# A change to a kernel

A Trainium2 kernel in raw Bass. Each change is traced through the code before it is run; then its result is given, and at the end why.

## The inputs

From the reference program:

~~~python
kernel_name = 'mk_flamingo_gated_d4_seqx_r8_39d388'
~~~

The reference program's inputs, by name, type and shape:

~~~text
x: float32 [32, 64, 128]
ctx_768: float32 [32, 64, 96]
g_xattn: float32 [4]
g_ffn: float32 [4]
L0_xattn_Wq: float32 [128, 128]
L0_xattn_bq: float32 [128]
L0_xattn_Wk: float32 [96, 128]
L0_xattn_bk: float32 [128]
L0_xattn_Wv: float32 [96, 128]
L0_xattn_bv: float32 [128]
L0_ffn_w_gate: float32 [512, 128]
L0_ffn_w_up: float32 [512, 128]
L0_ffn_w_down: float32 [128, 512]
L1_xattn_ln1_g: float32 [128]
L1_xattn_ln1_b: float32 [128]
L1_xattn_ln2_g: float32 [96]
L1_xattn_ln2_b: float32 [96]
L1_xattn_Wq: float32 [128, 128]
L1_xattn_bq: float32 [128]
L1_xattn_Wk: float32 [96, 128]
L1_xattn_bk: float32 [128]
L1_xattn_Wv: float32 [96, 128]
L1_xattn_bv: float32 [128]
L1_xattn_Wo: float32 [128, 128]
L1_xattn_bo: float32 [128]
L1_ffn_gate_w: float32 [16, 128]
L1_ffn_w1: float32 [16, 128, 128]
L1_ffn_w2: float32 [16, 128, 128]
L1_ffn_shared_gu: float32 [256, 128]
L1_ffn_shared_down: float32 [128, 128]
L2_xattn_Wq: float32 [128, 128]
L2_xattn_Wk: float32 [96, 128]
L2_xattn_Wv: float32 [96, 128]
L2_xattn_Wo: float32 [128, 128]
L2_xattn_bo: float32 [128]
L2_ffn_w_gate: float32 [128, 8]
L2_ffn_w1: float32 [8, 128, 256]
L2_ffn_w3: float32 [8, 128, 256]
L2_ffn_w2: float32 [8, 256, 128]
L3_xattn_w_q: float32 [128, 128]
L3_xattn_b_q: float32 [128]
L3_xattn_w_k: float32 [96, 128]
L3_xattn_b_k: float32 [128]
L3_xattn_w_v: float32 [96, 128]
L3_xattn_b_v: float32 [128]
L3_xattn_w_o: float32 [128, 128]
L3_xattn_b_o: float32 [128]
L3_ffn_Wg: float32 [8, 128]
L3_ffn_W1: float32 [8, 352, 128]
L3_ffn_W2: float32 [8, 352, 128]
L3_ffn_W3: float32 [8, 128, 352]
~~~

## The kernel

This version passes the check below. Parts that the changes do not touch are left out, as marked.

~~~python
from contextlib import ExitStack
import numpy as np
import concourse.bass as bass
from concourse import mybir
F32 = mybir.dt.float32
BF16 = mybir.dt.bfloat16
F32R = mybir.dt.float32r
U32 = mybir.dt.uint32
I32 = mybir.dt.int32
ALU = mybir.AluOpType
ACT = mybir.ActivationFunctionType
AX = mybir.AxisListType
P = 128
SEQS, LEN, DIM = 32, 64, 128
CTX = 96
TILES = SEQS * LEN // P
EPS = 1e-5
# ... lines 18 to 41 left out
class Tile:
    def __init__(self, pair, r, least_pair):
        self.t = pair * 2 + r
        self.par = r % 2
        self.half = pair + r // 2
        self.least = least_pair * 2 + r
def tile_steps(eng, body, depth):
    def steps(pair, least, ends):
        for r in range(2):
            def at(d, r=r):
                tile = Tile(pair, r - d, least)
                if ends and not 0 <= tile.t < TILES:
                    return None
                return tile
            body(at)
    for pair in range((TILES + depth + 1) // 2):
        steps(pair, pair, True)
def build(nc, a, out):
    with ExitStack() as ctx:
        def sb(name, shape, dt=F32):
            return ctx.enter_context(nc.sbuf_tensor(name, shape, dt))
        def sem(name):
            return ctx.enter_context(nc.semaphore(name))
        x = sb("x", [P, TILES, DIM])
        const = sb("const", [P, C_END])
        ident = const[:, C_IDENT:C_HEAD]
        head_mask = const[:, C_HEAD:C_VALUE]
        value_mask = const[:, C_VALUE:C_VALUE + 64].rearrange("p (m c) -> p m c", m=2)
        half_mask = value_mask[:, 0, 0:16]
        seq_mask = const[:, C_SEQ:C_IOTA]
        iota = const[:, C_IOTA:C_ABOVE]
        above = const[:, C_ABOVE:C_ROW]
        row_number = const[:, C_ROW:C_SPILL]
        spill_row = const[:, C_SPILL:C_END]
        ident16 = sb("ident16", [P, P], BF16)
        ones = sb("ones", [P, P])
        gates = sb("gates", [P, 8])
        att_w = sb("att_w", [P, 4, 4, P])
        att_col = sb("att_col", [P, 4, 2])
        att_row = sb("att_row", [1, 4, 2, P])
        ln_col = sb("ln_col", [P, 4])
        ctx_nat = sb("ctx_nat", [P, 2, P])
        ctx_norm = sb("ctx_norm", [P, 2, P])
        ctx_all = sb("ctx_all", [P, TILES, CTX])
        sent = sb("sent", [P, TILES, ROW])
        xn_all = sent[:, :, NOTE:ROW]
        sent_note = sent[:, :, 0:6].rearrange("p t (k c) -> p t k c", c=3)
# ... lines 89 to 97 stand in the diff
        ctxT = sb("ctxT", [P, TILES, P])
        qT = sb("qT", [P, 2, P])
        kT = sb("kT", [P, 2, P])
        kx = sb("kx", [P, 2, 2, 4, LEN])
        vz = sb("vz", [P, 4, 8, 2, 32])
        rinvT = sb("rinvT", [P, P])
        top = sb("top", [P, 2, HEADS])
        prob = sb("prob", [P, 2, HEADS * LEN])
        probT = sb("probT", [P, 2, 8, P])
        rsum = sb("rsum", [P, 2, HEADS])
        rinv = sb("rinv", [P, 2, HEADS])
        rgate = sb("rgate", [P, 2])
        on = sb("on", [P, 2, P])
        oT = sb("oT", [P, 2, P])
        bias_row = sb("bias_row", [P, P])
        value_col = sb("value_col", [P, 4])
        value_bias = sb("value_bias", [P, 4, P])
        space = sb("space", [P, 6144])
        q_nat = space[:, 0:1536].rearrange("p (n c) -> p n c", n=3)
        q_tmp = space[:, 1536:3072].rearrange("p (n c) -> p n c", n=3)
        q_int = sb("q_int", [P, 3, INNER], BF16)
        qw = sb("qw", [P, 3, INNER], BF16)
        q_sum = sb("q_sum", [P, 8])
        q_mean = sb("q_mean", [P, 8])
        q_scale = sb("q_scale", [P, 8])
        q_top = sb("q_top", [P, 3, TILES])
        q_gu = sb("q_gu", [P, TILES, 2])
        hs_col = sb("hs_col", [P, 2, 2])
        hs_inv = sb("hs_inv", [P, 2])
        hs_down = sb("hs_down", [P, TILES])
        sil = space[:, 3072:4096].rearrange("p (r c) -> p r c", r=2)
        hid = space[:, 4096:5120].rearrange("p (r c) -> p r c", r=2)
        hq_t = space[:, 5120:6144].rearrange("p (r c) -> p r c", r=2)
        hq = sb("hq", [P, 2, INNER], BF16)
        hqT = sb("hqT", [P, 2, 4, P], BF16)
        xT = sb("xT", [P, TILES, P])
        v1 = xT
        gate_nat = sb("gate_nat", [16, 2, P])
        gate_w = sb("gate_w", [P, 3, 16])
        logit = sb("logit", [P, TILES, 16])
        cent = sb("cent", [P, TILES, 16])
        ex = sb("ex", [P, TILES, 16])
        rmax = sb("rmax", [P, TILES])
# ... lines 141 to 159 left out
        empty = w_block[:, 0:BLOCKS * ROW].rearrange("p (a d) -> p a d", d=ROW)
        xq, xqT = (w_block[:, 4400 + 1024 * r:4400 + 1024 * r + 1024].bitcast(BF16).rearrange("p (t q) -> p t q", q=P) for r in (1, 2))
        w_up = w_block[:, 0:EXPERTS * 704].rearrange("p (e n) -> p e n", e=EXPERTS)
        w_down = w_block[:, EXPERTS * 704:].rearrange("p (e c n) -> p e c n", e=EXPERTS, c=3)
        b_h = space[:, 0:704].rearrange("p (r c) -> p r c", r=2)
        b_hT = space[:, 704:1472].rearrange("p (r c q) -> p r c q", r=2, c=3)
        b_xT = space[:, 1472:1728].rearrange("p (r q) -> p r q", r=2)
        b_y = space[:, 1728:2240].rearrange("p (r d) -> p r d", r=4)
        b_x = space[:, 2240:2240 + 6 * ROW].rearrange("p (r d) -> p r d", r=6)
        b_note = b_x[:, :, 0:6].rearrange("p r (k c) -> p r k c", c=3)
        b_pick = sb("b_pick", [P, 2, 2, 2])
        b_meta = sb("b_meta", [P, 6, 2])
        b_to = sb("b_to", [P, 6], U32)
        y_rows = x_split
        hits = sb("hits", [P, 2, TILES, EXPERTS])
        hit_pos = sb("hit_pos", [P, 2, TILES, EXPERTS])
        counted = sb("counted", [P, TILES * EXPERTS])
        runs = sb("runs", [P, 2, TILES, EXPERTS])
        blocks_of = sb("blocks_of", [P, 4, EXPERTS])
        beyond = sb("beyond", [P, 40, EXPERTS])
        owner_f = sb("owner_f", [P, 40])
        owner = sb("owner", [1, 40], I32)
        slot_f = sb("slot_f", [P, 2, TILES])
        slot = sb("slot", [P, 2, TILES], U32)
        ps = ctx.enter_context(nc.psum_tensor("ps", [P, 8, 512], F32))
        p_score = ps[:, 0:4, 0:256]
        p_o, p_sum = ps[:, 5, 0:P], ps[:, 5, P:2 * P]
        p_in = ps[:, 6, 0:256]
        p_v = ps[:, 7, 0:256]
        setup_loaded, later_loaded = sem("setup_loaded"), sem("later_loaded")
        x_loaded, ctx_all_loaded, q_loaded = sem("x_loaded"), sem("ctx_all_loaded"), sem("q_loaded")
        setup_zero = sem("setup_zero")
        setup_pad = sem("setup_pad")
        setup_done, later_done = sem("setup_done"), sem("later_done")
        gates_done = sem("gates_done")
        ctx_loaded = [sem("ctx_loaded0"), sem("ctx_loaded1")]
        ln_link = sem("ln_link")
        xn_ready = sem("xn_ready")
        xnn_ready = sem("xnn_ready")
        row_done, row_copied, x_biased = sem("row_done"), sem("row_copied"), sem("x_biased")
        x_stats, ctx_stats, moe_stats = sem("x_stats"), sem("ctx_stats"), sem("moe_stats")
        in_turned, in_copied = sem("in_turned"), sem("in_copied")
        qk_projected, v_projected = sem("qk_projected"), sem("v_projected")
# ... lines 203 to 209 stand in the diff
        qw_step, qw_rounded, qw_turned, qw_copied = sem("qw_step"), sem("qw_rounded"), sem("qw_turned"), sem("qw_copied")
        q_gu_ready, hs_top, hs_floor, q_stats = sem("q_gu_ready"), sem("hs_top"), sem("hs_floor"), sem("q_stats")
        q_down = sem("q_down")
        xq_ready, xq_turned, xq_copied = sem("xq_ready"), sem("xq_turned"), sem("xq_copied")
        gu_ready, silu_done, hid_ready = sem("gu_ready"), sem("silu_done"), sem("hid_ready")
        hs_ready, hq_scaled, hq_ready = sem("hs_ready"), sem("hq_scaled"), sem("hq_ready")
        hq_turned, hq_copied = sem("hq_turned"), sem("hq_copied")
        moe_xn, x_turned, x_copied = sem("moe_xn"), sem("x_turned"), sem("x_copied")
        gate_turned, gate_copied = sem("gate_turned"), sem("gate_copied")
        logits_done, logits_copied = sem("logits_done"), sem("logits_copied")
        route_link, route_asked, route_exp = sem("route_link"), sem("route_asked"), sem("route_exp")
        w_loaded = [sem("w_loaded0"), sem("w_loaded1")]
        w_turned, w_copied = sem("w_turned"), sem("w_copied")
        w_part, w_turned2 = sem("w_part"), sem("w_turned2")
        units_up, units_silu, units_h = sem("units_up"), sem("units_silu"), sem("units_h")
        moe_y, moe_used = sem("moe_y"), sem("moe_used")
        x_masked, x_low, x_high = sem("x_masked"), sem("x_low"), sem("x_high")
        w_masked, w_low, w_high = sem("w_masked"), sem("w_low"), sem("w_high")
        stored = sem("stored")
        const_loaded = sem("const_loaded")
        zero_ready, rows_zeroed = sem("zero_ready"), sem("rows_zeroed")
        w2_loaded = sem("w2_loaded")
        w3_loaded = [sem("w3_loaded0"), sem("w3_loaded1")]
        w3_turned, w3_copied = sem("w3_turned"), sem("w3_copied")
        hits_ready, ranked, slots_ready, owners_ready = sem("hits_ready"), sem("ranked"), sem("slots_ready"), sem("owners_ready")
        rows_placed = sem("rows_placed")
        b_loaded = [sem(f"b_loaded{r}") for r in range(6)]
        b_turned, b_copied, b_up = sem("b_turned"), sem("b_copied"), sem("b_up")
        b_silu, b_hid, b_hid_turned, b_hid_copied = sem("b_silu"), sem("b_hid"), sem("b_hid_turned"), sem("b_hid_copied")
        b_down, y_copied = sem("b_down"), sem("y_copied")
        b_noted, b_weighed, b_aimed = sem("b_noted"), sem("b_weighed"), sem("b_aimed")
        rows_numbered = sem("rows_numbered")
        y_stored = [sem(f"y_stored{r}") for r in range(4)]
        y_loaded = [sem(f"y_loaded{g}") for g in range(4)]
        added, combined = sem("added"), sem("combined")
        added_pool, combined_pool = sem("added_pool"), sem("combined_pool")
        rows2 = nc.dram_tensor("expert_rows2", (BLOCKS * P, ROW), F32, kind="Internal").ap()
        rows3 = nc.dram_tensor("expert_rows3", (BLOCKS * P, ROW), F32, kind="Internal").ap()
        results2 = nc.dram_tensor("expert_results2", (2 * TILES * P + BLOCKS * P, DIM), F32, kind="Internal").ap()
        results3 = nc.dram_tensor("expert_results3", (2 * TILES * P + BLOCKS * P, DIM), F32, kind="Internal").ap()
        ctx_d = a["ctx_768"].rearrange("(t b) s d -> t (b s) d", b=2)
        out_d = out.rearrange("(t b) s d -> (b s) t d", b=2)
        class Moe:
# ... lines 253 to 260 left out
        for L, m in MOES.items():
# ... lines 262 to 267 left out
            return 3 if L == 1 and n == 0 else LOADS[L]
        for par in range(2):
            c = 0
            for L, m in MOES.items():
                base_loads[L, par] = c
                c += sum(loads_of(L, n) for n in range(par, m.passes, 2))
        def loads_until(L, n, half):
            extra = 1 if L == 1 and n.par == 0 else 0
            return (half + 1) * LOADS[L] + base_loads[L, n.par] + extra
        def x_ready(eng, sub, tile=None):
            if sub == 0:
                return
            L = (sub - 1) // 2
            if sub == 4:
                eng.wait_ge(moe_used, 4 * (base_passes[L] + MOES[L].passes))
            elif sub == 6:
                eng.wait_ge(y_copied, BLOCKS)
            else:
                base = {1: 0, 2: 16, 3: 32, 5: 48, 7: 64}[sub]
                eng.wait_ge(x_done, base + (TILES if tile is None else tile.t + 1))
        xn_base = {0: 0, 4: 16, 6: 32}
        x_done_base = {0: 0, 1: 16, 2: 32, 4: 48, 6: 64}
        class Att:
            def __init__(self, L):
                self.L, self.sub, self.base = L, 2 * L, 16 * L
                self.multi = L >= 2
                self.base2 = 32 + 32 * (L - 2)
                self.mbase = 16 * (L - 2)
                self.obase = 16 * (L - 1)
                self.scale = [1.0, P ** -0.5, HEAD ** -0.5, HEAD ** -0.5][L]
                self.p_y, self.p_qk, self.p_v = (ps[:, 5, 256:384], ps[:, 6, 256:512], p_v) if self.multi else (ps[:, 2, 0:P], ps[:, 3, 0:256], p_v)
                self.p_oT = ps[:, 1, 0:P]
                self.y_at = 6 if self.multi else 7
        ATT = [Att(L) for L in range(4)]
        def free_again(eng, s, base, tile, lag, per=1):
            if base + per * (tile.least - lag + 1) > 0:
                eng.wait_ge(s, base + per * (tile.t - lag + 1))
        def att_sync(sp, A):
            def body(at):
                if (i := at(0)) is not None:
                    free_again(sp, in_turned, A.base, i, 2)
                    sp.dma_start(ctx_nat[:, i.par, 0:CTX], ctx_d[i.t]).then_inc(ctx_loaded[i.par], 16)
            tile_steps(sp, body, 0)
# ... lines 311 to 317 stand in the diff
                    r = i.par
                    pool.wait_ge(in_turned, A.base + i.t + 1)
                    pool.wait_ge(row_copied, A.L + 1)
                    pool.tensor_tensor(x[:, i.t, :], x[:, i.t, :], bias_row[:, :], ALU.add).then_inc(x_biased, 1)
                    pool.wait_ge(qk_copied, A.base + i.t + 1)
                    free_again(pool, scored, A.base, i, 2)
                    pool.tensor_tensor(kx[:, r, :, :, :],
                                       kT[:, r, :].rearrange("p (b k) -> p b k", b=2).unsqueeze(2).broadcast_to([P, 2, 4, LEN]),
                                       head_mask.unsqueeze(1).unsqueeze(3).broadcast_to([P, 2, 4, LEN]), ALU.mult).then_inc(k_spread, 1)
            tile_steps(pool, body, 2)
        def att_vector(dve, A):
            x_ready(dve, A.sub)
            if A.L == 0:
                qff_scales(dve)
                dve.wait_ge(ctx_all_loaded, 16)
            else:
                if A.L == 1:
                    dve.wait_ge(q_stats, TILES)
# ... lines 336 to 353 stand in the diff
                    dve.wait_ge(y_done, A.obase + i.t + 1)
                    dve.wait_ge(x_biased, A.base + i.t + 1)
                    dve.scalar_tensor_tensor(x[:, i.t, :], A.p_y, gates[:, A.L:A.L + 1], x[:, i.t, :],
                                             ALU.mult, ALU.add).then_inc(x_done, 1)
                if A.L == 1 and (i := at(A.y_at)) is not None:
                    add_output(i)
                if not A.multi and (i := at(0)) is not None:
                    free_again(dve, in_turned, A.base, i, 2)
                    if A.L != 1:
                        norm_tile(dve, A.sub, i)
                    else:
                        r = i.par
                        dve.tensor_scalar(xnn[:, r, :], x[:, i.t, :], moments[:, 0, i.t, 0:1], rstd[:, 2, bass.ds(i.t, 1)],
                                          ALU.subtract, ALU.mult)
                        dve.tensor_scalar(ctx_norm[:, r, 0:CTX], ctx_all[:, i.t, :], moments[:, 1, i.t, 0:1],
                                          rstd[:, 1, bass.ds(i.t, 1)], ALU.subtract, ALU.mult).then_inc(xnn_ready, 1)
                i, o = at(4), at(5)
                if not A.multi:
                    if i is not None:
                        dve.wait_ge(scored, A.base + i.t + 1)
                        free_again(dve, p_turned, A.base, i, 2)
                        dve.scalar_tensor_tensor(prob[:, i.par, 0:P], ps[:, 0, 0:P], A.scale, seq_mask, ALU.mult, ALU.add).then_inc(top_ready, 1)
                    if o is not None:
                        dve.wait_ge(exped, A.base + o.t + 1)
                        dve.reciprocal(rinv[:, o.par, 0:1], rsum[:, o.par, 0:1]).then_inc(sum_inverted, 1)
                    if i is not None:
                        dve.wait_ge(top_ready, A.base + i.t + 1)
                        dve.tensor_reduce(top[:, i.par, 0:1], prob[:, i.par, 0:P], AX.X, ALU.max, negate=True).then_inc(centered, 1)
                    if o is not None:
                        dve.wait_ge(sum_inverted, A.base + o.t + 1)
                        if A.L == 0:
                            dve.tensor_scalar(rgate[:, o.par:o.par + 1], rinv[:, o.par, 0:1], gates[:, 0:1], None, ALU.mult).then_inc(normed, 1)
                else:
                    sc = p_score.rearrange("p g (n k) -> p g n k", k=LEN)
                    if i is not None:
                        r = i.par
                        dve.wait_ge(scored, A.base + i.t + 1)
                        tp = top[:, r, :].rearrange("p (g n) -> p g n", g=4)
                        dve.tensor_reduce(tp, sc, AX.X, ALU.max).then_inc(top_ready, 1)
                    if (y := at(A.y_at)) is not None:
                        add_output(y)
                if A.multi and i is not None:
                    free_again(dve, p_turned, A.base2, i, 2, per=2)
# ... lines 397 to 399 left out
                if (i := at(5)) is not None:
                    r = i.par
                    dve.wait_ge(attended, A.base + i.t + 1)
                    if A.multi:
                        dve.reciprocal(rinvT[:, :], p_sum).then_inc(sum_inverted, 1)
                        free_again(dve, y_done, A.obase, i, 2)
                        dve.wait_ge(sum_inverted, A.base + i.t + 1)
                        dve.tensor_tensor(oT[:, r, :], p_o, rinvT[:, :], ALU.mult).then_inc(normed, 1)
                    else:
                        if A.L == 0:
                            dve.wait_ge(normed, A.base + i.t + 1)
                            dve.wait_ge(x_biased, A.base + i.t + 1)
                            dve.scalar_tensor_tensor(x[:, i.t, :], ps[:, 5, 0:P], rgate[:, r:r + 1], x[:, i.t, :],
                                                     ALU.mult, ALU.add).then_inc(x_done, 1)
                        else:
                            free_again(dve, o_turned, A.obase, i, 2)
                            dve.tensor_scalar(on[:, r, :], ps[:, 5, 0:P], rinv[:, r, 0:1], None, ALU.mult).then_inc(normed, 1)
                if (i := at(2)) is not None:
                    r = i.par
                    dve.wait_ge(v_projected, A.base + i.t + 1)
                    if A.multi:
                        free_again(dve, attended, A.base, i, 4)
                        for m in range(2):
                            last = dve.tensor_tensor(vz[:, i.t % 4, :, m, 16 * m:16 * m + 16],
                                                     A.p_v.rearrange("p (n m c) -> p n m c", m=2, c=16)[:, :, m, :],
                                                     half_mask.unsqueeze(1).broadcast_to([P, 8, 16]), ALU.mult)
                        last.then_inc(v_copied, 1)
                    else:
                        dve.tensor_copy(v1[:, i.t, :], p_v[:, 0:P]).then_inc(v_copied, 1)
                if not A.multi and (i := at(2)) is not None:
                    dve.wait_ge(in_turned, A.base + i.t + 1)
                    dve.tensor_tensor(x[:, i.t, :], x[:, i.t, :], bias_row[:, :], ALU.add).then_inc(x_biased, 1)
                if A.L == 0 and (i := at(0)) is not None:
                    dve.bn_stats(stats[:, 1, i.t, :], ctx_all[:, i.t, :]).then_inc(ctx_stats, 1)
                if (i := at(A.y_at + 1)) is not None:
                    dve.wait_ge(x_done, x_done_base[A.sub] + i.t + 1)
                    tile_stats(dve, i, A.base)
            tile_steps(dve, body, ATT_DEPTH)
        ln_links = [0]
        def linked_ln(dve, ins):
            ln_links[0] += 1
            ins.then_inc(ln_link, 1)
            dve.wait_ge(ln_link, ln_links[0])
        def tile_stats(dve, i, base):
            dve.bn_stats(stats[:, 0, i.t, :], x[:, i.t, :]).then_inc(x_stats, 1)
        def all_stats(dve, src):
# ... lines 446 to 474 stand in the diff
        def att_scalar(act, A):
            def body(at):
                def copy_probs(i, half):
                    act.wait_ge(p_turned, A.base2 + 2 * i.t + half + 1)
                    act.copy(probT[:, i.par, 4 * half:4 * half + 4, :],
                             ps[:, 4, :].rearrange("p (m q) -> p m q", q=P)).then_inc(p_copied_act, 1)
                if (i := at(5)) is not None:
                    free_again(act, attended, A.base, i, 2)
                    if A.multi:
                        copy_probs(i, 0)
                    else:
                        act.wait_ge(p_turned, A.base + i.t + 1)
                        act.copy(probT[:, i.par, 0, :], ps[:, 4, 0:P]).then_inc(p_copied_act, 1)
                if (i := at(1)) is not None:
                    r = i.par
                    act.wait_ge(in_turned, A.base + i.t + 1)
                    free_again(act, v_projected, A.base, i, 2)
                    if A.L == 1:
                        act.activation(inT[:, r, 0, :], p_in[:, 0:P], ACT.Identity, bias=ln_col[:, 1:2], scale=ln_col[:, 0:1])
                        act.activation(inT[:, r, 1, :], p_in[:, P:2 * P], ACT.Identity, bias=ln_col[:, 3:4],
                                       scale=ln_col[:, 2:3]).then_inc(in_copied, 1)
                    elif A.multi:
                        act.copy(inT[:, r, 0, :], p_in[:, 0:P]).then_inc(in_copied, 1)
                    else:
                        act.copy(inT[:, r, 0, :], p_in[:, 0:P])
                        act.copy(ctxT[:, i.t, :], p_in[:, P:2 * P]).then_inc(in_copied, 1)
                if A.multi and (i := at(5)) is not None:
                    copy_probs(i, 1)
                if A.L == 1 and (i := at(6)) is not None:
                    act.wait_ge(o_turned, A.obase + i.t + 1)
                    free_again(act, y_done, A.obase, i, 2)
                    act.copy(oT[:, i.par, :], A.p_oT).then_inc(o_copied, 1)
                if (i := at(4)) is not None:
                    r = i.par
                    act.wait_ge(centered, A.base + i.t + 1)
                    if A.multi:
                        act.activation(prob[:, r, :], prob[:, r, :], ACT.Exp, scale=A.scale).then_inc(exped, 1)
                    else:
                        free_again(act, sum_inverted, A.base, i, 2)
                        act.activation(prob[:, r, 0:P], prob[:, r, 0:P], ACT.Exp, bias=top[:, r, 0:1],
                                       accum_out=rsum[:, r, 0:1]).then_inc(exped, 1)
                if (i := at(2)) is not None:
                    r = i.par
# ... lines 518 to 520 left out
                    if A.multi:
                        free_again(act, k_spread, A.mbase, i, 2)
                    act.activation(kT[:, r, :], A.p_qk[:, P:2 * P], ACT.Identity, bias=att_col[:, A.L, 1:2]).then_inc(qk_copied, 1)
            tile_steps(act, body, ATT_DEPTH)
        def att_tensor(pe, A):
            wq, wk_, wv, wo = (att_w[:, A.L, n, :] for n in range(4))
            def body(at):
# ... lines 528 to 545 left out
                def turn_probs(i, half):
                    free_again(pe, p_copied_act, A.base2 + half, i, 1, per=2)
                    for m in range(4):
                        last = pe.transpose(ps[:, 4, P * m:P * m + P], prob[:, i.par, 512 * half + P * m:512 * half + P * m + P], ident)
# ... lines 550 to 565 left out
                if (i := at(1)) is not None:
# ... lines 567 to 569 left out
                    else:
                        pe.wait_ge(xn_ready, xn_base[A.sub] + i.t + 1)
                        if A.L == 0:
                            pe.wait_ge(ctx_loaded[r], 16 * (i.half + 1))
# ... lines 574 to 593 left out
                if (i := at(5)) is not None:
# ... lines 595 to 597 left out
                    if A.multi:
                        free_again(pe, normed, A.base, i, 1)
                        free_again(pe, x_done, x_done_base[A.sub], i, 1)
                        for b in range(2):
                            some = slice(LEN * b, LEN * b + LEN)
                            for m in range(2):
                                for g in range(4):
                                    rows = slice(32 * g, 32 * g + 32)
                                    pe.matmul(p_o[rows, some], vz[:, i.t % 4, 4 * b + g, m, :], probT[:, r, 2 * g + m, some],
                                              start=(m == 0), stop=(m == 1))
                        for m in range(2):
                            for g in range(4):
                                rows = slice(32 * g, 32 * g + 32)
# ... lines 611 to 618 left out
                if (i := at(3)) is not None:
                    r = i.par
                    pe.wait_ge(qk_copied, A.base + i.t + 1)
                    if A.multi:
                        pe.wait_ge(k_spread, A.mbase + i.t + 1)
                    free_again(pe, centered if A.multi else top_ready, A.base, i, 1)
                    if A.multi:
                        for b in range(2):
                            for g in range(4):
                                rows = slice(32 * g, 32 * g + 32)
# ... lines 629 to 647 left out
        def qff_scales(dve):
            link = [0]
            def linked(ins):
                link[0] += 1
                ins.then_inc(qw_step, 1)
                dve.wait_ge(qw_step, link[0])
            dve.wait_ge(q_loaded, 48)
            linked(dve.tensor_reduce(q_sum[:, 0:3], q_nat[:, :, :], AX.X, ALU.add, apply_absolute_value=True))
            dve.wait_ge(qw_turned, 1)
            linked(dve.tensor_scalar(q_mean[:, 0:3], ps[:, 3, 0:3], 1.0 / (INNER * DIM), EPS, ALU.mult, ALU.max))
            linked(dve.reciprocal(q_scale[:, 0:3], q_mean[:, 0:3]))
            linked(dve.tensor_scalar(q_mean[:, 6:7], q_mean[:, 2:3], gates[:, 4:5], None, ALU.mult))
        def qff_round_weights(pool):
            link = [0]
            def linked(ins):
                link[0] += 1
                ins.then_inc(qw_rounded, 1)
                pool.wait_ge(qw_rounded, link[0])
            pool.wait_ge(qw_step, 3)
            for n in range(3):
                linked(pool.tensor_scalar(q_tmp[:, n, :], q_nat[:, n, :], q_scale[:, n:n + 1], 1.0, ALU.mult, ALU.min))
                linked(pool.tensor_scalar(q_tmp[:, n, :], q_tmp[:, n, :], -1.0, ROUND, ALU.max, ALU.add))
                linked(pool.tensor_scalar(q_int[:, n, :], q_tmp[:, n, :], -ROUND, None, ALU.add))
        def qff_vector(dve):
            dve.wait_ge(x_stats, TILES)
            dve.wait_ge(ctx_stats, TILES)
            norm_roots(dve, 0, 1)
            for t in range(TILES):
                ins = dve.tensor_scalar(xn_all[:, t, :], x[:, t, :], moments[:, 0, t, 0:1], rstd[:, 0, t:t + 1],
                                        ALU.subtract, ALU.mult)
            linked_ln(dve, ins)
            linked_ln(dve, dve.tensor_reduce(q_top[:, 0, :], xn_all[:, :, :], AX.X, ALU.max, apply_absolute_value=True))
            linked_ln(dve, dve.tensor_scalar(q_top[:, 1, :], q_top[:, 0, :], EPS, 1.0 / 127.0, ALU.max, ALU.mult))
            linked_ln(dve, dve.reciprocal(q_top[:, 2, :], q_top[:, 1, :]))
            for t in range(TILES):
                ins = dve.tensor_scalar(xn_all[:, t, :], xn_all[:, t, :], q_top[:, 2, t:t + 1], ROUND, ALU.mult, ALU.add)
            linked_ln(dve, ins)
            for g in range(4):
                dve.tensor_scalar(xq[:, 4 * g:4 * g + 4, :], xn_all[:, 4 * g:4 * g + 4, :], -ROUND, None, ALU.add).then_inc(xq_ready, 1)
# ... lines 687 to 690 left out
            def body(at):
                if (i := at(5)) is not None:
                    dve.wait_ge(q_down, i.t + 1)
                    dve.wait_ge(hs_ready, 2 * i.t + 2)
                    dve.scalar_tensor_tensor(x[:, i.t, :], ps[:, Q_Y + i.par, 0:P], hs_down[:, bass.ds(i.t, 1)], x[:, i.t, :],
                                             ALU.mult, ALU.add).then_inc(x_done, 1)
                if (i := at(3)) is not None:
# ... lines 698 to 700 left out
                    dve.tensor_scalar(hq[:, r, :], hq_t[:, r, :], -ROUND, None, ALU.add).then_inc(hq_ready, 1)
# ... lines 702 to 714 left out
                if (i := at(1)) is not None:
                    r = i.par
                    dve.wait_ge(hs_top, i.t + 1)
                    dve.tensor_scalar(hs_col[:, r, 1:2], hs_col[:, r, 0:1], EPS, 1.0 / 127.0, ALU.max, ALU.mult).then_inc(hs_floor, 1)
# ... lines 719 to 794 left out
        class Pass:
            def __init__(self, n, par, half, least):
                self.n, self.par, self.half, self.least = n, par, half, least
            def next(self):
                return Pass(self.n + 1, 1 - self.par, self.half + self.par, self.least + 1)
# ... lines 800 to 827 left out
        def turn_weights(pe, M, n):
            L, r = M.layer, n.par
            pe.wait_ge(w_loaded[r], 16 * loads_until(L, n, n.half))
# ... lines 831 to 956 left out
        def split_vector(dve, M, n):
            L, r = M.layer, n.par
            wide = P
            kinds = slice(0, 2 if isinstance(n.n, int) and n.n == 0 else 1)
# ... lines 961 to 968 left out
        def split_scalar(act, M, n):
            L, r = M.layer, n.par
            wide = P
            kinds = slice(0, 2 if isinstance(n.n, int) and n.n == 0 else 1)
# ... lines 973 to 975 left out
        def moe_vector(dve, M):
# ... lines 977 to 982 left out
            for g in range(4):
                some = slice(4 * g, 4 * g + 4)
                dve.wait_ge(x_copied, 4 * (L - 1) + g + 1)
                dve.tensor_scalar(xn_all[:, some, :].bitcast(U32), xT[:, some, :].bitcast(U32), HIGH_BITS, None,
                                  ALU.bitwise_and).then_inc(x_masked, 1)
                dve.wait_ge(x_masked, 4 * (L - 1) + g + 1)
                dve.tensor_tensor(x_lo[:, some, :], xT[:, some, :], xn_all[:, some, :], ALU.subtract).then_inc(x_low, 1)
# ... lines 990 to 994 left out
            linked(dve.tensor_reduce(rz[:, :], ex[:, :, :], AX.X, ALU.add))
# ... lines 996 to 1004 left out
            linked(dve.tensor_reduce(rz[:, :], best[:, :, 0:4], AX.X, ALU.add))
# ... lines 1006 to 1008 left out
            def finish_routing():
                first = M.shared
                dst = ew[:, :, first:first + E]
                for k in range(K):
# ... lines 1013 to 1016 left out
                    else:
                        linked(dve.tensor_tensor(hitw[:, :, 0:E], hit[:, :, 0:E], wide(wk[:, :, k], E), ALU.mult))
                        linked(dve.tensor_tensor(dst, dst, hitw[:, :, 0:E], ALU.add))
                if M.shared:
                    linked(dve.tensor_scalar(ew[:, :, 0], ew[:, :, 1], 0.0, gate, ALU.mult, ALU.add))
            def body(n, more):
                up = L != 1 or (isinstance(n.n, int) and n.n == 0)
                def add(g):
# ... lines 1025 to 1027 left out
                    for j in range(4):
                        t = 4 * g + j
                        last = dve.scalar_tensor_tensor(x[:, t, :], ps[:, BANK_Y[g % 2], P * j:P * j + P], ew[:, t, bass.ds(n.n, 1)],
                                                        x[:, t, :], ALU.mult, ALU.add)
# ... lines 1032 to 1037 left out
                for g in range(4):
# ... lines 1039 to 1049 left out
                    if g:
                        add(g - 1)
                add(3)
# ... lines 1053 to 1057 left out
        def norm_tokens(dve, L):
            dve.wait_ge(x_stats, 16 * (L + 1))
            norm_roots(dve, 0)
            for g in range(4):
                for t in range(4 * g, 4 * g + 4):
                    ins = dve.tensor_scalar(xn_all[:, t, :], x[:, t, :], moments[:, 0, t, 0:1], rstd[:, 0, t:t + 1],
                                            ALU.subtract, ALU.mult)
                ins.then_inc(moe_xn, 1)
            def linked(ins):
                route_links[0] += 1
                ins.then_inc(route_link, 1)
                dve.wait_ge(route_link, route_links[0])
            return linked
        class Blocks:
# ... lines 1072 to 1077 left out
            def count(self, ring, r, b):
# ... lines 1079 to 1083 left out
        def blocks_vector(dve, B):
# ... lines 1085 to 1099 left out
            for k in range(2):
                ins = dve.tensor_tensor(hits[:, k, :, :], number, wide(bestf[:, :, k], E), ALU.is_equal)
            linked(ins)
            dve.tensor_tensor(counted[:, :].rearrange("p (t e) -> p t e", e=E), hits[:, 0, :, :], hits[:, 1, :, :],
                              ALU.add).then_inc(hits_ready, 1)
            if L == 2:
                dve.wait_ge(route_exp, 2)
                linked(dve.tensor_scalar(wk[:, :, 0], rz[:, :], 0.5, 0.5, ALU.mult, ALU.add))
                linked(dve.tensor_scalar(wk[:, :, 1], rz[:, :], -0.5, 0.5, ALU.mult, ALU.add))
# ... lines 1109 to 1119 left out
            for step in (1, 2, 4, 8):
                dve.tensor_copy(runs[:, 1 - src, 0:step, :], runs[:, src, 0:step, :])
                linked(dve.tensor_tensor(runs[:, 1 - src, step:TILES, :], runs[:, src, step:TILES, :],
                                         runs[:, src, 0:TILES - step, :], ALU.add))
                src = 1 - src
            until, place = runs[:, src, :, :], runs[:, 1 - src, :, :]
            need, first = blocks_of[:, 2, :], blocks_of[:, 3, :]
            linked(dve.tensor_scalar(need, until[:, TILES - 1, :], 1.0 / P, 127.0 / 256.0, ALU.mult, ALU.add))
            linked(dve.tensor_scalar(need, need, ROUND, None, ALU.add))
            linked(dve.tensor_scalar(need, need, -ROUND, None, ALU.add))
            linked(dve.tensor_copy(blocks_of[:, 0, :], need))
            at = 0
            for step in (1, 2, 4):
                dve.tensor_copy(blocks_of[:, 1 - at, 0:step], blocks_of[:, at, 0:step])
                linked(dve.tensor_tensor(blocks_of[:, 1 - at, step:E], blocks_of[:, at, step:E], blocks_of[:, at, 0:E - step], ALU.add))
                at = 1 - at
            ends = blocks_of[:, at, :]
            linked(dve.tensor_tensor(first, ends, need, ALU.subtract))
            linked(dve.tensor_scalar(first, first, float(P), None, ALU.mult))
            linked(dve.tensor_tensor(place, until, total, ALU.subtract))
            linked(dve.tensor_tensor(place, place, before, ALU.add))
            linked(dve.tensor_tensor(place, place, first.unsqueeze(1).broadcast_to([P, TILES, E]), ALU.add))
            for k in range(2):
                ins = dve.tensor_tensor(hit_pos[:, k, :, :], hits[:, k, :, :], place, ALU.mult)
            linked(ins)
            linked(dve.tensor_reduce(slot_f[:, :, :], hit_pos[:, :, :, :], AX.X, ALU.add))
# ... lines 1146 to 1148 left out
            linked(dve.tensor_reduce(owner_f[:, :], beyond[:, :, :], AX.X, ALU.add))
            linked(dve.tensor_scalar(owner_f[:, :], owner_f[:, :], float(E - 1), None, ALU.min))
            dve.tensor_copy(owner[:, :], owner_f[0:1, :]).then_inc(owners_ready, 1)
            for s in range(BLOCKS + 2):
                if s < BLOCKS:
                    r = s % 6
                    dve.wait_ge(b_loaded[r], 16 * B.count(6, r, s))
                    if s >= 6:
                        dve.wait_ge(y_stored[(s - 6) % 4], 16 * B.count(4, (s - 6) % 4, s - 6))
# ... lines 1158 to 1160 left out
                    dve.tensor_tensor(b_meta[:, r, :], b_pick[:, s % 2, 0, :], b_pick[:, s % 2, 1, :], ALU.add).then_inc(b_weighed, 1)
                    dve.wait_ge(b_weighed, B.base + s + 1)
                    dve.tensor_tensor(b_to[:, r:r + 1], b_meta[:, r, 1:2], b_x[:, r, 6:7], ALU.add).then_inc(b_aimed, 1)
# ... lines 1164 to 1167 left out
                if s >= 2:
                    b = s - 2
                    dve.wait_ge(b_down, B.base + b + 1)
                    if b >= 4:
                        dve.wait_ge(y_stored[b % 4], 16 * B.count(4, b % 4, b - 4))
                    dve.tensor_scalar(b_y[:, b % 4, :], ps[:, BANK_BY[b % 2], 0:P], b_meta[:, b % 6, 0:1], None, ALU.mult).then_inc(y_copied, 1)
        def add_results(eng, B, g, k):
            for t in range(4 * g, 4 * g + 4):
                ins = eng.tensor_tensor(x[:, t, :], x[:, t, :], y_rows[:, k, t, :], ALU.add)
            return ins
        def combine(dve, B):
# ... lines 1179 to 1183 left out
            if B.layer == 2:
# ... lines 1185 to 1191 left out
                linked_ln(dve, ins)
# ... lines 1193 to 1223 left out
        def blocks_tensor(pe, B):
# ... lines 1225 to 1253 left out
            def turn_rows(b):
                pe.wait_ge(b_loaded[b % 6], 16 * B.count(6, b % 6, b))
# ... lines 1256 to 1309 left out
        def blocks_sync(sp, B):
# ... lines 1311 to 1323 left out
            for r in range(4):
                sp.wait_ge(y_stored[r], 16 * B.count(4, r, BLOCKS - 1 - (BLOCKS - 1 - r) % 4))
# ... lines 1326 to 1414 left out
        def setup_norms(dve):
            dve.wait_ge(x_loaded, 16)
            all_stats(dve, x)
            norm_roots(dve, 0)
        def setup_vector(dve):
            dve.wait_ge(const_loaded, 16)
            dve.wait_ge(setup_loaded, SETUP)
            dve.wait_ge(setup_pad, 1)
            dve.tensor_copy(ident16[:, :], ident).then_inc(setup_done, 1)
        def later_pool(pool):
            pool.wait_ge(later_loaded, LATER)
            pool.memset(vz[:, :, :, :, :], 0.0)
            pool.memset(sent[:, :, NOTE - 1], 0.0)
            pool.tensor_copy(sent[:, :, 2], row_number)
            pool.tensor_scalar(sent[:, :, 5], row_number, float(TILES * P), None, ALU.add).then_inc(rows_numbered, 1)
            for L in (1, 3):
                ins = pool.tensor_scalar(value_bias[:, L, :], ones[:, :], value_col[:, L:L + 1], None, ALU.mult)
            ins.then_inc(later_done, 1)
        block = ctx.enter_context(nc.Block())
        @block.sync
        def _(sp):
            later = setup_sync(sp)
            sp.wait_ge(setup_pad, 1)
            att_sync(sp, ATT[0])
            later()
            sp.wait_ge(zero_ready, 2)
            for rows in (rows2, rows3):
                sp.dma_start(rows.rearrange("(p a) d -> p a d", p=P), empty[:, :, :]).then_inc(rows_zeroed, 16)
            sp.wait_ge(rows_zeroed, 32)
            sp.wait_ge(x_done, 32)
            blocks_weights(sp)
            moe_sync(sp, MOES[1])
            blocks_sync(sp, BLOCK[2])
            for e in range(2):
                load_expert(sp, e)
            blocks_sync(sp, BLOCK[3])
            for g in range(4):
                if g < 3:
                    sp.wait_ge(combined, 3 + g + 1)
                else:
                    sp.wait_ge(combined_pool, 2)
                sp.dma_start(out_d[:, 4 * g:4 * g + 4, :], x[:, 4 * g:4 * g + 4, :]).then_inc(stored, 16)
            sp.wait_ge(stored, 64)
# ... lines 1458 to 1467 stand in the diff
            act.wait_ge(setup_loaded, SETUP)
            act.activation(gates[:, :], gates[:, :], ACT.Tanh).then_inc(gates_done, 1)
            for L in range(4):
                if L == 1:
                    act.wait_ge(later_loaded, LATER)
                    act.wait_ge(later_done, 1)
                att_scalar(act, ATT[L])
                if L == 0:
                    qff_turn_weights(act)
                if L == 0:
                    qff_scalar(act)
                elif L == 1:
                    moe_scalar(act, MOES[1])
                else:
                    blocks_scalar(act, BLOCK[L])
        @block.tensor
        def _(pe):
            pe.wait_ge(const_loaded, 16)
            pe.wait_ge(setup_loaded, SETUP)
            pe.wait_ge(setup_pad, 1)
            for L in range(4):
                if L == 1:
                    pe.wait_ge(later_loaded, LATER)
                    pe.wait_ge(later_done, 1)
                att_tensor(pe, ATT[L])
                if L == 0:
                    pe.wait_ge(setup_done, 1)
                    x_ready(pe, 1)
                    qff_prepare_tensor(pe)
                if L == 0:
                    qff_tensor(pe)
                elif L == 1:
                    moe_tensor(pe, MOES[1])
                else:
                    blocks_tensor(pe, BLOCK[L])
        @block.vector
        def _(dve):
            setup_norms(dve)
            setup_vector(dve)
            dve.wait_ge(gates_done, 1)
            for L in range(4):
                att_vector(dve, ATT[L])
                if L == 0:
# ... lines 1511 to 1543 left out
~~~

## The check

Each version is built for the chip and then run in the instruction-level simulator with its race detector on. The run must end, and the outputs must be finite and agree with the reference within bounds. A version can fail by a data race, a semaphore race, a deadlock, NaN or inf, wrong values, a read of memory that it has not written, or a refusal by the build. The simulator fills memory that was never written with NaN and refuses most reads of bytes that still belong to an earlier tile. The race detector takes semaphore waits and drains, with what follows from them, as order. Queue order serves between TensorE's matmuls and transposes, except in the row-tile case below; on another engine it does not order a compute instruction's write after an earlier compute instruction's read, whatever the distance. It also counts as data races, when nothing orders them, two engines on one PSUM bank and 32-partition quadrant, reads included; two matmuls from different row tiles of one tiling mode into one bank and quadrant; and two Pool instructions in which different Q7 cores both read or both write the same 16 partitions, the cores being counted from each operand's start partition. A wait on an engine's compute instruction covers its earlier compute instructions. Most reads of SBUF or PSUM bytes last written under another tensor's name are refused, padding included.

## Change 1, to the kernel above

~~~diff
--- before.py
+++ after.py
@@ -89,9 +89,8 @@
         stats = sb("stats", [P, 2, TILES, 6])
         moments = sb("moments", [P, 3, TILES, 2])
         rstd = sb("rstd", [P, 3, TILES])
-        nr_a = sb("nr_a", [P, 3, TILES])
-        nr_i = sb("nr_i", [P, 3, TILES], I32)
-        nr_t = sb("nr_t", [P, 3, TILES])
+        var = sb("var", [P, 3, TILES])
+        minus_half = sb("minus_half", [P, 3, TILES])
         xn = sb("xn", [P, 2, P])
         xnn = sb("xnn", [P, 2, P])
         inT = sb("inT", [P, 2, 2, P])
@@ -203,7 +202,8 @@
         qk_copied, v_copied = sem("qk_copied"), sem("v_copied")
         scored, top_ready, centered, exped = sem("scored"), sem("top_ready"), sem("centered"), sem("exped")
         p_turned, p_copied_act = sem("p_turned"), sem("p_copied_act")
-        roots_ready, k_spread = sem("roots_ready"), sem("k_spread")
+        var_ready, half_ready = sem("var_ready"), sem("half_ready")
+        moments_ready, roots_ready, k_spread = sem("moments_ready"), sem("roots_ready"), sem("k_spread")
         attended, sum_inverted, normed = sem("attended"), sem("sum_inverted"), sem("normed")
         o_turned, o_copied, y_done = sem("o_turned"), sem("o_copied"), sem("y_done")
         x_done = sem("x_done")
@@ -311,7 +311,7 @@
         def att_pool(pool, A):
             def body(at):
                 if (i := at(0)) is not None:
-                    pool.wait_ge(roots_ready, A.L - 1)
+                    pool.wait_ge(roots_ready, 2 * A.L + 2)
                     free_again(pool, in_turned, A.base, i, 2)
                     norm_tile(pool, A.sub, i)
                 if (i := at(2)) is not None:
@@ -336,18 +336,17 @@
                     norm_roots(dve, 0)
                 elif A.L == 2:
                     dve.wait_ge(moe_stats, 4)
-                    norm_roots(dve, 0, done=(roots_ready, 1))
+                    norm_roots(dve, 0)
                 else:
                     combine(dve, BLOCK[2])
-                    norm_roots(dve, 0, done=(roots_ready, 2))
+                    norm_roots(dve, 0)
             dve.wait_ge(row_done, A.L + 1)
             dve.tensor_scalar(bias_row[:, :], ps[:, 7, 0:P], gates[:, A.L:A.L + 1], None, ALU.mult).then_inc(row_copied, 1)
             dve.wait_ge(row_copied, A.L + 1)
             if A.L == 1:
                 second = moments[:, 2, :, 1]
                 linked_ln(dve, dve.tensor_tensor(second, moments[:, 0, :, 1], rstd[:, 0, :], ALU.mult))
-                linked_ln(dve, dve.tensor_tensor(second, second, rstd[:, 0, :], ALU.mult))
-                norm_roots(dve, 2)
+                ask_roots(dve, dve.tensor_tensor(second, second, rstd[:, 0, :], ALU.mult))
                 linked_ln(dve, dve.tensor_tensor(rstd[:, 2, :], rstd[:, 2, :], rstd[:, 0, :], ALU.mult))
             def body(at):
                 def add_output(i):
@@ -446,29 +445,24 @@
             for t in range(TILES):
                 ins = dve.bn_stats(stats[:, 0, t, :], src[:, t, :])
             linked_ln(dve, ins)
-        def norm_roots(dve, first, last=None, done=None):
+        asked = [0]
+        def norm_roots(dve, first, last=None):
             last = first if last is None else last
-            def linked(ins):
-                linked_ln(dve, ins)
-            for n in range(first, min(last, 1) + 1):
+            for n in range(first, last + 1):
                 for t in range(TILES):
                     ins = dve.bn_aggr(moments[:, n, t, :], stats[:, n, t, :])
-            if first < 2:
-                linked(ins)
-            some = slice(first, last + 1)
-            root, var, half, guess = rstd[:, some, :], nr_a[:, some, :], nr_t[:, some, :], nr_i[:, some, :]
-            linked(dve.tensor_scalar(var, moments[:, some, :, 1], EPS, None, ALU.add))
-            linked(dve.tensor_scalar(guess, var.bitcast(I32), 1, None, ALU.arith_shift_right))
-            linked(dve.tensor_scalar(root.bitcast(I32), guess, -1.0, float(0x5F3759DF), ALU.mult, ALU.add))
-            for n in range(3):
-                linked(dve.tensor_tensor(half, var, root, ALU.mult))
-                linked(dve.scalar_tensor_tensor(half, half, -0.5, root, ALU.mult, ALU.mult))
-                ins = dve.scalar_tensor_tensor(root, half, 1.5, root, ALU.add, ALU.mult)
-                if n < 2 or not done:
-                    linked(ins)
-            if done:
-                ins.then_inc(done[0], 1)
-                dve.wait_ge(done[0], done[1])
+            ask_roots(dve, ins)
+        def ask_roots(dve, ins, wait=True):
+            asked[0] += 1
+            ins.then_inc(moments_ready, 1)
+            if wait:
+                dve.wait_ge(roots_ready, asked[0])
+        def pool_roots(pool, count, first, last=None):
+            some = slice(first, (first if last is None else last) + 1)
+            pool.wait_ge(moments_ready, count)
+            pool.tensor_scalar(var[:, some, :], moments[:, some, :, 1], EPS, None, ALU.add).then_inc(var_ready, 1)
+            pool.wait_ge(var_ready, count)
+            pool.tensor_tensor(rstd[:, some, :], var[:, some, :], minus_half[:, some, :], ALU.pow).then_inc(roots_ready, 1)
         def norm_tile(eng, sub, i):
             eng.tensor_scalar(xn[:, i.par, :], x[:, i.t, :], moments[:, 0, i.t, 0:1], rstd[:, 0, bass.ds(i.t, 1)],
                               ALU.subtract, ALU.mult).then_inc(xn_ready, 1)
@@ -1458,10 +1452,19 @@
         @block.gpsimd
         def _(pool):
             setup_pool(pool)
+            pool.memset(minus_half[:, :, :], -0.5).then_inc(half_ready, 1)
+            pool.wait_ge(half_ready, 1)
+            pool_roots(pool, 1, 0)
             qff_round_weights(pool)
+            pool_roots(pool, 2, 0, 1)
             later_pool(pool)
+            pool_roots(pool, 3, 0)
+            pool_roots(pool, 4, 2)
+            pool_roots(pool, 5, 0)
             for L in (2, 3):
+                pool_roots(pool, 2 * L + 2, 0)
                 att_pool(pool, ATT[L])
+                pool_roots(pool, 2 * L + 3, 0)
                 blocks_pool(pool, BLOCK[L])
         @block.scalar
         def _(act):
~~~

### Trace

1. The diff, hunk by hunk.
 - SBUF: `nr_a`, `nr_i`, `nr_t` go; `var` and `minus_half`, each [P, 3, 16] F32 (192 bytes per partition), come.
 - Semaphores: `var_ready`, `half_ready`, `moments_ready` are added; `roots_ready` stays.
 - `att_pool`: the wait becomes `roots_ready >= 2 * A.L + 2`.
 - `att_vector`: the `done=` arguments go; for L == 1 the index 2 root uses `ask_roots`.
 - `norm_roots`: the integer-guess and Newton chain on DVE is replaced by a `moments_ready` increment and a wait on `roots_ready`; `pool_roots` computes `var` and `rstd` on Pool with `ALU.pow`.
 - Pool block: a memset of `minus_half`, and `pool_roots` calls numbered 1 to 5 and then two per layer.

2. Space and names. Three 192-byte tensors become two, so SBUF shrinks. The printed semaphores come to about 135 against the 256 on the core, of which some are reserved; three more should fit. `minus_half` is written on [:, :, :] under its own name before any read. `var[:, some]` is written before each read of the same slice. No stale name arises.

3. Do the counts match? The DVE requests in program order are:
 - `setup_norms`: 1, slice 0.
 - `qff_vector`, `norm_roots(dve, 0, 1)`: 2, slices 0 and 1.
 - `att_vector` L=1, `norm_roots(dve, 0)`: 3, slice 0. Then `ask_roots` on `second`: 4, slice 2.
 - `norm_tokens` in layer 1: 5, slice 0. Its call in `moe_vector` is left out, but it supplies the `linked` used there.
 - `att_vector` L=2: 6. `norm_tokens`: 7. L=3: 8 and 9.
 The Pool side is (1,0), (2,0,1), (3,0), (4,2), (5,0), then 2L+2 and 2L+3, which is 6, 7, 8, 9. Every number and slice agrees. `att_pool` waits for 6 or 8, which Pool's preceding instruction reaches by itself.

4. Can Pool's new blocking points make a cycle at the start? Pool does `setup_pool`, the memset, then waits `moments_ready >= 1`. DVE gives that after `x_loaded` and `all_stats`, without any wait on Pool, and then waits `roots_ready >= 1`. `setup_vector` needs `setup_pad`; its incrementer is in left-out lines, and `setup_pool` comes before request 1 in any case. The body of `setup_pool` is left out, so whether it waits on a later DVE instruction is not shown; no printed line suggests it.

5. Next, `qff_round_weights` waits `qw_step >= 3`. DVE makes steps 1 to 3 in `qff_scales` at the head of `att_vector` L=0, after request 1 and before request 2. Step 2 needs `qw_turned` from PE, whose printed start waits only on loads and `setup_pad`. Pool then does nine linked instructions and reaches `pool_roots(2)`. Attention of layer 0 has no Pool part: the norm and the bias add are on DVE. So DVE arrives at request 2 without Pool's help.

6. `later_pool` now runs after request 2. Who needs it earlier? PE and ACT wait `later_done` only at L == 1, after their layer 0 qff work. `later_pool` itself waits `later_loaded`, issued by `later()` after `att_sync(ATT[0])`, which layer 0 serves. DVE request 3 waits `q_stats` first, supplied by the layer 0 qff work, and then Pool, which has passed `later_pool`. No cycle. Its writes to `sent` columns 2, 5 and NOTE-1 do not touch `xn_all`, which begins at NOTE, even though DVE may now be writing there at the same time.

7. Middle trips. Request 4 follows request 3 with `row_done` in between, which PE supplies at L=1 after `later_done`; already given. Request 5 follows attention 1, again with no Pool work. For L=2, DVE waits `moe_stats`, asks 6, Pool answers and enters `att_pool`. The last attention tile on DVE needs `k_spread` from Pool, through PE's scores and then `y_done`, so request 7 comes after Pool has left `att_pool`. `blocks_pool(2)` then serves the blocks before `combine` and request 8. The end is the same with 9.

8. Orders within a request. `ins.then_inc(moments_ready, 1)` sits on the last `bn_aggr` (or the second multiply), and a wait on it covers the earlier 16 or 32. Pool reads `moments` after that. `var_ready` separates the write and read of `var`. `pow` increments `roots_ready`, on which DVE waits before reading `rstd`. Pool's own read in `norm_tile` stands behind `roots_ready >= 6` or 8. The GPSIMD page of the Trainium skill warns that consecutive Pool instructions are no barrier between cores; here the waits exist and all operands start at partition 0.

9. Write after read. `rstd` slice 0 is overwritten by Pool in request 3 after DVE reads in `qff_vector`: these precede request 3's increment. Pool's own `norm_tile` reads of layer 2 precede its wait on `var_ready >= 7`, ahead of the `pow` of request 7. `var` is rewritten in request n+1, but `moments_ready` n+1 comes only after DVE saw `roots_ready` n, so the earlier `pow` is complete. `moments` is rewritten by DVE after the same wait; for request 7 Pool's `norm_tile` reads reach DVE through `xn_ready`, PE, `y_done` and `x_done`. `rstd[:, 2]` is rewritten by DVE after `roots_ready >= 4`, and request 5 touches only slice 0.

10. Which orders went with the removed `linked` calls? They ordered DVE with its earlier instructions. The round trip DVE, Pool, DVE gives the same order up to the increment. The `ln_link` count is kept by `linked_ln` itself, so fewer calls shift nothing.

11. Semaphore races? `moments_ready` is incremented by DVE alone, and `roots_ready`, `var_ready`, `half_ready` by Pool alone. Each request blocks until it is answered, so no wait can be met by two different increments.

12. Legality of `pool.tensor_tensor(..., ALU.pow)`: SBUF fp32 operands, shapes [P, n, 16] on all three, and `moments[:, some, :, 1]` a strided 3-D view. No PSUM is touched. The Trainium skill does not say whether Pool takes `pow` between tensors; a tensor of -0.5 is a natural form for it. This stays as the remaining risk.

13. Values. `var` is a variance plus 1e-5, hence positive, so the power is finite. For index 2, `second` is variance times `rstd` squared, near 1, plus EPS, as before. The replaced chain approximated the same root, so the result is at least as close. Quantised rounding may shift rarely, well inside what an approximate root already allowed.

14. Weighing. No order or count fails on printed lines. The riskiest new access is Pool's write of `rstd`, closed by `pool.wait_ge(moments_ready, count)` before it and, after it, by `dve.wait_ge(roots_ready, asked[0])` for DVE's reads and `pool.wait_ge(roots_ready, 2 * A.L + 2)` for Pool's own read in `norm_tile`. The leftover doubts are the acceptance of `pow` on Pool and the unseen `setup_pool`. The forecast is that the version passes.

Verdict before the run: it passes the check (chance of passing: 87 in 100).

### Result

The version passed the check. It also gave the right result on a Trainium2 chip.

## Why change 1 passed

A near version failed with a data race:

~~~text
RaceCondition: Single-core race (core 0)
READ(rstd) without proper synchronization with prior op WRITE(rstd) which is Pool instruction #45, but this READ is only synchronized with Pool instructions through #44.
Prior Instruction I-546 :  PL TensorTensor wait:S[var_ready]>=6 out=[dt.float32@rstd_set:[[48, 128], [1, 16]]] in=[dt.float32@var_set:[[48, 128], [1, 16]], dt.float32@minus_half_set:[[48, 128], [1, 16]]] op=AluOpType.pow  update:S[roots_ready]++1
[cut]
~~~

From that version to this one:

~~~diff
--- before.py
+++ after.py
@@ -312,5 +312,5 @@
             def body(at):
                 if (i := at(0)) is not None:
-                    pool.wait_ge(roots_ready, A.L - 1)
+                    pool.wait_ge(roots_ready, 2 * A.L + 2)
                     free_again(pool, in_turned, A.base, i, 2)
                     norm_tile(pool, A.sub, i)
~~~

The easiest place to break was Pool's read of the roots it had just written. `pool_roots(pool, 2 * L + 2, 0)` ends with the `ALU.pow` into `rstd`. `att_pool` follows on the same engine, and `norm_tile` reads `rstd[:, 0, ...]`. The line that keeps this right is `pool.wait_ge(roots_ready, 2 * A.L + 2)`, which is 6 for L=2 and 8 for L=3: exactly the value that `pow` sets.

The near version differs only there. `A.L - 1` gives 1, already met by request 1, so nothing waited for request 6. Its message names that pair: the `pow` with `wait:S[var_ready]>=6` writing `rstd` is Pool instruction #45, and the read is ordered only through #44, likely the `var` instruction that `var_ready` covers. The old constants fitted the old kernel, where DVE alone raised `roots_ready`, to 1 and 2.

The rule that decides the case, from the message, is that a Pool read after a Pool write needs a wait that covers that write, or an explicit drain. The GPSIMD page warns of this where a different core wrote the partitions. Here both operands start at partition 0, so each core reads its own partitions; the page does not settle harm on a chip, and the near version on a chip is not run.

DVE is held by `dve.wait_ge(roots_ready, asked[0])`, with nine requests matching nine answers.

The trace in hindsight. The forecast was right. Step 3 decided it, matching nine requests and slices and noting that `att_pool` waits for 6 or 8; step 8 applied this to `norm_tile`. Step 8 has one false count: "covers the earlier 16 or 32". There are 16 or 32 `bn_aggr` in all, so 15 or 31 come before the last. The order it claims is unaffected. Step 12's doubt, whether Pool takes `pow` between tensors, is settled by the build, the simulator and the chip run. Steps 3, 4, 5 and 7 rested partly on left-out lines: the `norm_tokens` calls, `setup_pool`, the source of `qw_turned`, and `blocks_pool`. The pass shows that no deadlock arose there.

To carry over. When a semaphore's increments move to another engine and grow in number, recompute every constant waited on it, and check that a Pool read of a Pool-written tensor stands behind a wait that covers that write, or an explicit drain.
